# A change to a kernel

A Trainium2 kernel in raw Bass. Each change is traced through the code before it is run; then its result is given, and at the end why.

## The kernel

This version passes the check below. Parts that the changes do not touch are left out, as marked.

~~~python
from contextlib import ExitStack
import concourse.bass as bass
from concourse import mybir
ALU = mybir.AluOpType
ACT = mybir.ActivationFunctionType
F32 = mybir.dt.float32
BF16 = mybir.dt.bfloat16
I32 = mybir.dt.int32
X = mybir.AxisListType.X
P = 128
NODES = 6250
EDGES = 200000
D = 256
HEADS = 8
DH = D // HEADS
KC = D // P
# ... lines 17 to 27 left out
STEPS = BATCH // 2
DEPTH = 3
RING_STEPS = DEPTH * STEPS
LAG = 2 * STEPS
W = HEADS + D
HOLD = VC * P // BATCH
ROWTAB = 2 * HEADS * (BATCH + 1) + 2 * BATCH + P
BIG = 1.0e30
SB = 7
ST = BLOCKS // SB
EXPERTS = 8
HID = 512
HC = HID // P
EPS = 1e-5
TOP = 2
PAIR = 2 * P
PAIRS = -(-(ROWS * TOP + EXPERTS * (PAIR - 1)) // PAIR)
PAIRS = PAIRS - 1 if ROWS * TOP + EXPERTS * (PAIR - 1) < PAIRS * PAIR else PAIRS
PLACES = 2 * PAIRS
NOWHERE = 1 << 20
SCALE = float(DH) ** -0.5
assert ST * SB == BLOCKS and VISITS % (2 * BATCH) == 0 and D == HEADS * DH
class Core:
    def __init__(self, nc, stack):
        self.nc = nc
        self.stack = stack
    def sem(self, name):
        return self.stack.enter_context(self.nc.semaphore(name))
def wait_here(eng, core):
    eng.sem_inc(core.waited, 1)
def need(eng, sem, count):
    if not isinstance(count, int) or count > 0:
        eng.wait_ge(sem, count)
def rounds(eng, first, second):
    first(0)
    first(1)
    second(0)
    with eng.Fori(0, ST - 2) as i:
        first(i + 2)
        second(i + 1)
    second(ST - 1)
def tensors(nc, stack):
    def sb(name, shape, dt):
        return stack.enter_context(nc.sbuf_tensor(name, shape, dt))
    def ps(name, shape, dt):
        return stack.enter_context(nc.psum_tensor(name, shape, dt))
    return sb, ps
def phase_prepare(nc, core, d):
    NB1 = BLOCKS + 1
    full = TILES // P * P // P
    left = TILES - full * P
    HALF = GROUPS // 2
    with ExitStack() as st:
        sb, ps = tensors(nc, st)
        diag = sb("p_diag", [P, P], I32)
        iota_i = sb("p_iota_i", [P, P], I32)
        w_rows = sb("p_w_rows", [P, 4 * KC, D], F32)
# ... lines 85 to 91 stand in the diff
        rstd = sb("p_rstd", [P, 2, SB], F32)
        xhT = sb("p_xhT", [P, 3, KC, P], F32)
        kv = sb("p_kv", [P, SB, 2 * D], F32)
        first = sb("r_first", [P, full + 1], I32)
        firstf = sb("r_firstf", [P, full + 1], F32)
        bound_i = sb("r_bound_i", [P, NB1], I32)
        bound = sb("r_bound", [P, NB1], F32)
        visit_i = sb("r_visit_i", [P, VC], I32)
        visit = sb("r_visit", [P, VC], F32)
        below = sb("r_below", [P, NB1, full + 1], F32)
        cnt = sb("r_cnt", [P, NB1], F32)
        T = sb("r_T", [P, NB1], F32)
        size = sb("r_size", [P, BLOCKS], F32)
        size_i = sb("r_size_i", [P, BLOCKS], I32)
        size_q = sb("r_size_q", [P, BLOCKS], I32)
        one = sb("r_one", [P, BLOCKS], F32)
        gend = sb("r_gend", [P, BLOCKS], F32)
        v0 = sb("r_v0", [P, BLOCKS], F32)
        rel = sb("r_rel", [P, BLOCKS], F32)
        steps = sb("r_steps", [P, 3, BLOCKS], F32)
        ge = sb("r_ge", [P, VC, BLOCKS], F32)
        tmp = sb("r_tmp", [P, VC, BLOCKS], F32)
        vb = sb("r_vb", [P, VC], F32)
        vt = sb("r_vt", [P, VC], F32)
        vend = sb("r_vend", [P, VC], F32)
        ok = sb("r_ok", [P, VC], F32)
        tile_i = sb("r_tile_i", [P, VC], I32)
        rows = sb("r_rows", [P, VC, 2 * P], I32)
        src_f = sb("r_src_f", [P, VC, P], F32)
        loc_f = sb("r_loc_f", [P, VC, P], F32)
        dst_f = sb("r_dst_f", [P, VC, P], F32)
        inside, below_end = rows[:, :, 0:P].bitcast(F32), rows[:, :, P:2 * P].bitcast(F32)
        begins = sb("r_begins", [P, VC, P + 1], F32)
        ends = sb("r_ends", [P, VC, 3], F32)
        before = sb("r_before", [1, 3], F32)
        block_i = sb("r_block_i", [P, VC], I32)
        meta = sb("r_meta", [P, HOLD, 2 * BATCH], I32)
        this = sb("r_this", [BATCHES, BATCH, 3], F32)
        prev = sb("r_prev", [BATCHES, BATCH, 3], F32)
        enter = sb("r_enter", [BATCHES, BATCH + 1], F32)
        many = sb("r_many", [BATCHES, BATCH], F32)
        going = sb("r_going", [BATCHES, 1], F32)
        through = sb("r_through", [BATCHES, 2, BATCH], F32)
        table = sb("r_table", [BATCHES, ROWTAB], F32)
        same = sb("r_same", [1, GROUPS], F32)
        tp = [ps(f"p_tp{i}", [P, 512], F32) for i in range(2)]
# ... lines 138 to 146 stand in the diff
        iotas, first_in, step, cnt_ps, tile_ready = (core.sem("r_" + n) for n in
                                                     ("iotas", "first_in", "step", "cnt_ps", "tile_ready"))
        rows_in, meta_tp, meta_used, split = (core.sem("r_" + n) for n in ("rows_in", "meta_tp", "meta_used", "split"))
# ... lines 150 to 165 stand in the diff
                pool.iota(diag[:, :], pattern=[[1, P]], base=0, channel_multiplier=-1).then_inc(iota_done, 1)
                pool.iota(iota_i[:, :], pattern=[[1, P]], base=0, channel_multiplier=0).then_inc(iota_done, 1)
                pool.memset(first[:, :], 1 << 20).then_inc(padded, 1)
                pool.iota(bound_i[:, :], pattern=[[P, NB1]], base=0, channel_multiplier=0).then_inc(iotas, 1)
                pool.iota(visit_i[:, :], pattern=[[P, VC]], base=0, channel_multiplier=1).then_inc(iotas, 1)
                pool.memset(core.acc[:, 0:W], 0.0)
                pool.memset(core.acc[:, W:].rearrange("p (n w) -> p n w", w=W)[:, :, 0:HEADS], 0.0)
                last_row = pool.to_reg(PAD_TILE)
                pool.wait_ge(tile_ready, 1)
                for c in range(VC):
                    pool.indirect_dma_start(rows[:, c, :], None, d["edges"],
                                            bass.IndirectOffsetOnAxis(ap=tile_i[:, c:c + 1], axis=0),
# ... lines 178 to 188 stand in the diff
                    sp.dma_start(visits, ends[:, :, :]).then_inc(ends_out, 16)
                    sp.dma_start(d["ends_table"][0:1, :], before[:, :]).then_inc(ends_out, 16)
                    sp.dma_start(d["block_table"].rearrange("(c p) -> p c", p=P).unsqueeze(2),
                                 block_i[:, :].unsqueeze(2), allow_slow_non_contiguous=True).then_inc(ends_out, 16)
                    sp.dma_start(d["begins_table"].rearrange("(c p) e -> p c e", p=P), begins[:, :, :]
                                 ).then_inc(begins_out, 16)
                def tables_back():
                    sp.wait_ge(ends_out, 48)
                    sp.dma_start(this[:, :, :], d["ends_table"][1:VISITS + 1, :]
                                 .rearrange("(b v) k -> b v k", v=BATCH)).then_inc(ends_in, 16)
                    sp.dma_start(prev[:, :, :], d["ends_table"][0:VISITS, :]
                                 .rearrange("(b v) k -> b v k", v=BATCH)).then_inc(ends_in, 16)
                    sp.dma_start(core.block_of[:, :].unsqueeze(2),
                                 d["block_table"][0:VISITS].rearrange("(o g v) -> o g v", o=1, v=GV)[:, :, 0:1],
                                 allow_slow_non_contiguous=True).then_inc(ends_in, 16)
                    sp.wait_ge(meta_used, 2 * VC)
                    sp.dma_start(d["meta_table"], meta[:, :, :].rearrange("p b k -> p (b k)")).then_inc(begins_out, 16)
# ... lines 206 to 212 stand in the diff
                             dst_first[0:full * P, :].rearrange("(p c) o -> p c o", c=full),
# ... lines 214 to 227 stand in the diff
                        tables_back()
                    if n == 44:
                        row_table()
                sp.wait_ge(begins_out, 48)
                sp.wait_ge(ends_in, 48)
                sp.wait_ge(wff_out, 16)
                for j in range(SB):
                    sp.wait_ge(kv_out[j], 16 * ST)
            @block.vector
            def _(dve):
                done = [0]
                chain = core.sem("r_chain")
                def then(ins):
                    done[0] += 1
                    ins.then_inc(chain, 1)
# ... lines 243 to 252 stand in the diff
                        if t >= 2:
                            dve.wait_ge(s["std"], t - 1)
                        dve.bn_aggr(mv[:, t % 2, j, :], stats[:, t % 2, j, :]).then_inc(s["mv"], 1)
                def invert(t):
                    dve.wait_ge(s["std"], t + 1)
                    dve.reciprocal(rstd[:, t % 2, :], std[:, t % 2, :]).then_inc(s["rstd"], 1)
# ... lines 259 to 265 stand in the diff
                    dve.wait_ge(s["qkvp"], n + 1)
                    if n >= SB:
                        dve.wait_ge(kv_out[n % SB], 16 * (n // SB))
                    if n == 0:
                        dve.wait_ge(b_in, 16)
                    dve.tensor_tensor(core.acc[:, (n + 1) * W + HEADS:(n + 2) * W], qp[n % 2][:, 0:D],
                                      b_qkv[:, 0:D], ALU.add)
                    dve.tensor_tensor(kv[:, n % SB, :], qp[n % 2][:, D:3 * D], b_qkv[:, D:3 * D],
                                      ALU.add).then_inc(s["qkv"], 1)
                def count_tiles():
                    dve.wait_ge(iotas, 2)
                    dve.wait_ge(first_in, 32)
                    dve.tensor_copy(bound[:, :], bound_i[:, :])
                    dve.tensor_copy(visit[:, :], visit_i[:, :])
                    dve.memset(one[:, :], 1.0)
                    then(dve.tensor_copy(firstf[:, :], first[:, :]))
                    then(dve.tensor_tensor(below[:, :, :], firstf[:, :].unsqueeze(1).to_broadcast([P, NB1, full + 1]),
                                           bound[:, :].unsqueeze(2).to_broadcast([P, NB1, full + 1]), ALU.is_lt))
                    dve.tensor_reduce(cnt[:, :], below[:, :, :], X, ALU.add).then_inc(step, 1)
                def group_sizes():
                    dve.wait_ge(cnt_ps, 1)
                    then(dve.tensor_scalar(T[:, :], sums_ps[:, 0:NB1], -1.0, 0.0, ALU.add, ALU.max))
                    then(dve.tensor_tensor(size[:, :], T[:, 1:NB1], T[:, 0:BLOCKS], ALU.subtract))
                    then(dve.tensor_scalar(size_i[:, :], size[:, :], float(GV), None, ALU.add))
                    then(dve.tensor_scalar(size_q[:, :], size_i[:, :], GV.bit_length() - 1, None,
                                           ALU.arith_shift_right))
                    then(dve.tensor_copy(size[:, :], size_q[:, :]))
                    then(dve.tensor_tensor_scan(gend[:, :], one[:, :], size[:, :], 0.0, ALU.mult, ALU.add))
                def visit_starts():
                    then(dve.tensor_tensor(v0[:, :], gend[:, :], size[:, :], ALU.subtract))
                    then(dve.tensor_scalar(v0[:, :], v0[:, :], float(GV), None, ALU.mult))
                    then(dve.tensor_tensor(rel[:, :], T[:, 0:BLOCKS], v0[:, :], ALU.subtract))
                    dve.memset(steps[:, 0, 0:1], 0.0)
                    dve.memset(steps[:, 0, 1:BLOCKS], 1.0)
                    dve.tensor_copy(steps[:, 1, 0:1], rel[:, 0:1])
                    dve.tensor_tensor(steps[:, 1, 1:BLOCKS], rel[:, 1:BLOCKS], rel[:, 0:BLOCKS - 1], ALU.subtract)
                    dve.tensor_copy(steps[:, 2, 0:1], T[:, 1:2])
                    dve.tensor_tensor(steps[:, 2, 1:BLOCKS], T[:, 2:NB1], T[:, 1:BLOCKS], ALU.subtract)
                    then(dve.tensor_tensor(ge[:, :, :], visit[:, :].unsqueeze(2).to_broadcast([P, VC, BLOCKS]),
                                           v0[:, :].unsqueeze(1).to_broadcast([P, VC, BLOCKS]), ALU.is_ge))
                def look_up(n):
                    out = (vb, vt, vend)[n]
                    then(dve.tensor_tensor(tmp[:, :, :], ge[:, :, :],
                                           steps[:, n, :].unsqueeze(1).to_broadcast([P, VC, BLOCKS]), ALU.mult))
                    then(dve.tensor_reduce(out[:, :], tmp[:, :, :], X, ALU.add))
                def tiles_of_visits():
                    then(dve.tensor_tensor(vt[:, :], vt[:, :], visit[:, :], ALU.add))
                    then(dve.tensor_tensor(ok[:, :], vt[:, :], vend[:, :], ALU.is_le))
                    then(dve.tensor_scalar(vt[:, :], vt[:, :], -float(PAD_TILE), None, ALU.add))
                    then(dve.tensor_tensor(vt[:, :], vt[:, :], ok[:, :], ALU.mult))
                    then(dve.tensor_copy(block_i[:, :], vb[:, :]))
                    dve.tensor_scalar(vb[:, :], vb[:, :], float(P), None, ALU.mult)
                    dve.tensor_scalar(tile_i[:, :], vt[:, :], float(PAD_TILE), None, ALU.add).then_inc(tile_ready, 1)
# ... lines 319 to 378 left out
                dve.wait_ge(iota_done, 2)
                dve.tensor_scalar(core.ident[:, :], diag[:, :], 0.0, None, ALU.is_equal).then_inc(ident_done, 1)
                dve.tensor_copy(core.iota_bf[:, :], iota_i[:, :])
                dve.memset(core.ones[:, :], 1.0)
                dve.memset(core.eps[:, :], EPS).then_inc(ident_done, 1)
                moments(0, range(SB))
                aggregate(0)
                invert(0)
                normalize(0, range(SB))
                count_tiles()
                for n in range(BLOCKS):
                    t, j = n // SB, n % SB
                    if t + 1 < ST:
                        if j < 3:
                            moments(t + 1, ((0, 1, 2), (3, 4), (5, 6))[j])
                        if j == 2:
                            aggregate(t + 1)
                        if j == 3:
                            invert(t + 1)
                        if j >= 3:
                            normalize(t + 1, ((0, 1), (2, 3), (4, 5), (6,))[j - 3])
                    biased(n)
                    if n == 0:
                        group_sizes()
                    if n == 1:
                        visit_starts()
                    if 2 <= n < 5:
                        look_up(n - 2)
                    if n == 5:
                        tiles_of_visits()
                    if n == 16:
                        read_rows()
                    if 17 <= n < 24:
                        locals_of((2 * (n - 17), 2 * (n - 17) + 1))
                    if n == 24:
                        inside_low()
                    if n == 25:
                        inside_high()
                    if n == 26:
                        inside_both()
                    if n == 27:
                        masked()
                    if n == 28:
                        unmasked()
                    if n == 29:
                        boundaries()
                    if n == 30:
                        penalties()
                    if n == 42:
                        same_blocks()
                        entering()
                    if n == 43:
                        row_tables()
            @block.tensor
            def _(pe):
                def turn(n):
                    t, j = n // SB, n % SB
                    pe.wait_ge(s["xh"], n + 1)
# ... lines 437 to 443 stand in the diff
                    pe.wait_ge(s["xhT"], n + 1)
                    if n >= 2:
                        pe.wait_ge(s["qkv"], n - 1)
                    for lo, hi in ((0, 512), (512, 768)):
                        for k in range(KC):
                            mm = pe.matmul(qp[n % 2][:, lo:hi], xhT[:, n % 3, k, :], wqkvT[:, k, lo:hi],
                                           start=(k == 0), stop=(k == KC - 1))
                    mm.then_inc(s["qkvp"], 1)
                def turn_meta(c):
                    pe.wait_ge(split, c + 1)
                    if c >= 1:
                        pe.wait_ge(meta_used, 2 * c)
                    pe.transpose(meta_ps[:, 0, :], src_f[:, c, :], core.ident[:, :])
                    pe.transpose(meta_ps[:, 1, :], loc_f[:, c, :], core.ident[:, :]).then_inc(meta_tp, 1)
                def keep_row(h):
                    if h == 0:
                        pe.wait_ge(same_ready, 1)
                    else:
                        pe.wait_ge(keep_used, 1)
# ... lines 463 to 473 stand in the diff
                    if n + 1 < BLOCKS:
                        turn(n + 1)
                    project(n)
                    if n == 0:
# ... lines 478 to 492 stand in the diff
                        act.wait_ge(s["rstd"], t - 1)
                    act.activation(std[:, t % 2, :], mv[:, t % 2, :, 1], ACT.Sqrt, bias=core.eps[:, :]
                                   ).then_inc(s["std"], 1)
                def copy_turned(n):
                    act.wait_ge(s["tp"], n + 1)
                    if n >= 3:
                        act.wait_ge(s["qkvp"], n - 2)
                    act.copy(xhT[:, n % 3, :, :], tp[n % 2][:, 0:2 * P].rearrange("p (k e) -> p k e", k=KC)
                             ).then_inc(s["xhT"], 1)
                def copy_meta(c):
                    act.wait_ge(meta_tp, c + 1)
                    batches = meta[:, c * P // BATCH:(c + 1) * P // BATCH, :]
                    act.copy(batches[:, :, 0:BATCH], meta_ps[:, 0, :].rearrange("p (b v) -> p b v", v=BATCH)
                             ).then_inc(meta_used, 1)
                    act.copy(batches[:, :, BATCH:].bitcast(F32),
                             meta_ps[:, 1, :].rearrange("p (b v) -> p b v", v=BATCH)).then_inc(meta_used, 1)
                def copy_keep(h):
# ... lines 510 to 523 stand in the diff
                        copy_meta(n - 18)
                    if 43 <= n < 45:
                        copy_keep(n - 43)
def batches(eng, body, total, after, before=2, unroll=2):
    loops = (total - before - 2) // unroll
    def peeled(B):
        body(lambda k, off=0: k * B + off, B // unroll, B % unroll, B)
    for B in range(before):
        peeled(B)
    with eng.Fori(0, loops) as i:
        for c in range(unroll):
            body(lambda k, off=0: i * (unroll * k) + ((before + c) * k + off), i + before // unroll, c, None)
    for B in range(before + unroll * loops, total + after):
        peeled(B)
def has(B, n, off):
    return B is None or 0 <= STEPS * B + n + off < STEPS * BATCHES
def phase_attention(nc, core, d):
    SPAN = HEADS * (BATCH + 1)
    with ExitStack() as st:
        sb, ps = tensors(nc, st)
        kv_ring = sb("a_kv_ring", [P, 2 * RING_STEPS, 2 * D], F32)
        onehot = sb("a_onehot", [P, RING_STEPS, 2, P], F32)
        onehotT = sb("a_onehotT", [P, 2, 2, P], F32)
        meta = sb("a_meta", [P, DEPTH, 2 * BATCH], I32)
        begins = sb("a_begins", [P, DEPTH, P + 1], F32)
        rows = sb("a_rows", [1, DEPTH, ROWTAB], F32)
        prod = sb("a_prod", [P, 2, 2 * D], F32)
        att = sb("a_att", [P, DEPTH, BATCH * HEADS], F32)
        fwd = sb("a_fwd", [P, P], F32)
        segmax = sb("a_segmax", [P, P], F32)
        diff = sb("a_diff", [P, P], F32)
        ends = sb("a_ends", [1, 2, SPAN], F32)
        chain = sb("a_chain", [1, 2, SPAN], F32)
        carry = sb("a_carry", [1, 2, P], F32)
        drop = sb("a_drop", [1, 2, HEADS], F32)
        factor = sb("a_factor", [P, DEPTH, HEADS], F32)
        tp = [ps(f"a_tp{i}", [P, 512], F32) for i in range(2)]
        q_edge = [ps(f"a_q_edge{i}", [P, 2 * D], F32) for i in range(3)]
        total = ps("a_total", [P, 512], F32)
        turn = ps("a_turn", [P, 512], F32)
        p_ps = ps("a_p", [P, 512], F32)
        FIRST, LAST, CARRY, SCALES = P, 2 * P, 3 * P, 3 * P + 2
        back = turn[:, P:2 * P]
        row_in = [core.sem(f"a_row_in{i}") for i in range(RING_STEPS)]
        meta_in = [core.sem(f"a_meta_in{i}") for i in range(DEPTH)]
        begins_in = [core.sem(f"a_begins_in{i}") for i in range(DEPTH)]
        rows_in = [core.sem(f"a_rows_in{i}") for i in range(DEPTH)]
        apart, onehot_done, tp_done, onehotT_done, q_edge_done, prod_done, att_done, pv_done, mm_done = (
            core.sem("a_" + n) for n in ("apart", "onehot", "tp", "onehotT", "q_edge", "prod", "att", "pv", "mm"))
        kept = core.sem("a_kept")
        turned, segmax_done, ends_turned, ends_done, carry_done, carried, diff_scans, diff_done, diff_turned = (
            core.sem("a_" + n) for n in ("turned", "segmax", "ends_turned", "ends", "carry", "carried", "diff_scans",
                                         "diff", "diff_turned"))
        p_ready, p_done, own, scaled = (core.sem("a_" + n) for n in ("p_ready", "p", "own", "scaled"))
        ends_cleared = core.sem("a_ends_cleared")
        OWN = 5
        with nc.Block() as block:
            @block.sync
            def _(sp):
# ... lines 583 to 596 left out
            def _(pool):
# ... lines 598 to 611 left out
            def _(dve):
# ... lines 613 to 634 left out
                def maxima(at, rounds, c, n, B):
# ... lines 636 to 638 left out
                    pen, row = begins[:, c, :], rows[:, c, :]
                    owned = lambda k: at(OWN, k - OWN)
                    if n == 1:
                        need(dve, turned, at(1))
                        need(dve, begins_in[c], 16 * (rounds + 1))
                        in_visit_scans(pen, turn[:, 0:P], owned(1)).then_inc(segmax_done, 1)
                    elif n == 3:
# ... lines 646 to 648 left out
                        dve.tensor_tensor_scan(chain[:, 0, :], row[:, 0:SPAN], ends[:, 0, :], -BIG, ALU.add, ALU.max)
                        dve.tensor_tensor_scan(chain[:, 1, :][:, ::-1], row[:, SPAN:2 * SPAN][:, ::-1],
# ... lines 651 to 655 left out
                        for way, first in ((0, 0), (1, 1)):
                            enter = row[:, 2 * SPAN + way * BATCH:2 * SPAN + (way + 1) * BATCH]
# ... lines 658 to 701 left out
            def _(pe):
                def turn_one_hots(at, c, n, B, ahead):
# ... lines 704 to 708 left out
                    for u in range(2):
                        mm = pe.transpose(tp[s % 2][:, u * P:(u + 1) * P], onehot[:, (c * STEPS + s) % RING_STEPS, u, :],
                                          core.ident[:, :])
                    mm.then_inc(tp_done, 1)
                def expand_queries(at, c, n, B, ahead):
# ... lines 714 to 719 left out
                    for u in range(2):
                        mm = pe.matmul(q_edge[(c * STEPS + s) % 3][:, u * D:(u + 1) * D], onehotT[:, s % 2, u, :],
                                       core.acc[:, bass.ds(blk * W + (W + HEADS), D)], start=True, stop=True)
                    mm.then_inc(q_edge_done, 1)
                def sum_values(at, c, n, B):
# ... lines 725 to 733 left out
                    for u in range(2):
                        mm = pe.matmul(total[:, 0:W], onehot[:, slot, u, :],
                                       kv_ring[:, 2 * slot + u, D - HEADS:2 * D], start=False, stop=True,
                                       skip_group_check=True)
                    mm.then_inc(mm_done, 1)
                def maxima(at, c, n, B):
# ... lines 740 to 742 left out
                    if n == 0:
                        need(pe, att_done, at(STEPS))
                        need(pe, p_done, at(1, -1))
                        pe.transpose(turn[:, 0:P], att[:, c, :], core.ident[:, :]).then_inc(turned, 1)
                    elif n == 2:
                        need(pe, segmax_done, at(1))
                        pe.transpose(turn[0:1, FIRST:FIRST + P], segmax[:, 0:1], core.ident[:, :])
                        pe.transpose(turn[0:1, LAST:LAST + P], segmax[:, P - 1:P], core.ident[:, :]
                                     ).then_inc(ends_turned, 1)
                    elif n == 4:
                        need(pe, carry_done, at(1))
                        for way in range(2):
                            pe.transpose(turn[:, CARRY + way:CARRY + way + 1], carry[0:1, way, :],
                                         core.ident[0:1, 0:1])
                        pe.matmul(turn[:, SCALES:SCALES + HEADS], rows[0:1, c, 2 * SPAN + 2 * BATCH:], drop[0:1, 1, :],
                                  start=True, stop=True).then_inc(carried, 1)
                    elif n == 6:
                        need(pe, diff_done, at(1))
                        pe.transpose(back, diff[:, :], core.ident[:, :]).then_inc(diff_turned, 1)
# ... lines 762 to 767 left out
                pe.matmul(total[:, 0:W], core.ident[:, :], core.acc[:, 0:W], start=True, stop=True)
# ... lines 769 to 777 left out
            def _(act):
                def copy_turned(at, c, n, B, ahead):
# ... lines 780 to 784 left out
                    act.copy(onehotT[:, s % 2, :, :], tp[s % 2][:, 0:2 * P].rearrange("p (u e) -> p u e", u=2)).then_inc(onehotT_done, 1)
# ... lines 786 to 808 left out
                def keep_total(at, n, B):
                    if has(B, n, -LAG - 1):
# ... lines 811 to 813 left out
                        act.copy(core.acc[:, bass.ds(blk * W, W)], total[:, 0:W])
# ... lines 815 to 817 left out
                def copy_ends(at, n, B):
# ... lines 819 to 824 left out
                    act.copy(run[:, :, 1:BATCH + 1], turn[0:1, LAST:LAST + P].rearrange("o (v h) -> o h v", h=HEADS))
                    act.copy(rear[:, :, 0:BATCH], turn[0:1, FIRST:FIRST + P].rearrange("o (v h) -> o h v", h=HEADS)
# ... lines 827 to 856 left out
def phase_node(nc, core, d):
    with ExitStack() as st:
        sb, ps = tensors(nc, st)
        inv_l = sb("n_inv_l", [P, 2, SB, HEADS], F32)
        x_t = sb("n_x", [P, SB, D], F32)
# ... lines 862 to 865 left out
        stats = sb("n_stats", [P, 2, SB, 6], F32)
# ... lines 867 to 872 left out
        wffT = sb("n_wffT", [P, KC, D], F32)
# ... lines 874 to 877 left out
        x_in, z_out = core.sem("n_x_in"), core.sem("n_z_out")
        par_in = core.sem("n_par_in")
        names = ("lmax", "inv_l", "xb", "o", "o_tp", "oT", "yp", "y1", "stats", "mv", "std", "rstd", "ln",
                 "z_tp", "xnT", "lp", "logits")
        s = {n: core.sem("n_s_" + n) for n in names}
        def overlapped(eng, later):
            later(0, first=True)
            later(1)
            with eng.Fori(0, ST - 4) as i:
                later(i + 2)
            later(ST - 2, before_last=True)
            later(ST - 1, last=True)
        def free_slot(eng, sem, n, j):
            need(eng, sem, n if j == 0 else n - 1)
        def y1_at(n):
            return core.acc[:, bass.ds(n * W + HEADS, D)]
        with nc.Block() as block:
            @block.sync
            def _(sp):
                sp.dma_start(b_ff[:, :], d["b_ff"].partition_broadcast(P)).then_inc(par_in, 16)
                sp.dma_start(br[:, :], d["br"].partition_broadcast(P)).then_inc(par_in, 16)
                sp.dma_start(wffT[:, :, :], d["wff_table"]).then_inc(par_in, 16)
# ... lines 900 to 904 left out
                def weights():
                    sp.dma_start(core.w1[:, :, :, :], d["W1"].rearrange("e (k p) h -> p e k h", p=P)
                                 ).then_inc(core.w_in, 16)
                    sp.dma_start(core.w2[:, :, :, :], d["W2"].rearrange("e (c p) o -> p e c o", p=P)
                                 ).then_inc(core.w_in, 16)
                    sp.dma_start(core.b2[:, :], d["b2"]).then_inc(core.w_in, 16)
                    sp.dma_start(core.b1_rows[:, :], d["b1"].rearrange("e (c p) -> (e c) p", p=P)
                                 ).then_inc(core.w_in, 16)
                def first(t):
                    need(sp, s["y1"], t * SB)
                    sp.dma_start(x_t[:, :, :], d["x"][bass.ds(t * SB * P, SB * P), :]
                                 .rearrange("(j p) c -> p j c", p=P)).then_inc(x_in, 16)
# ... lines 917 to 925 left out
                sp.wait_ge(core.w_in, 64)
            @block.gpsimd
            def _(pool):
                pool.wait_ge(par_in, 16 * (4 + 2 * KC))
                def first(t):
# ... lines 931 to 938 left out
                    for j in range(SB):
                        pool.wait_ge(x_in, 16 * (t + 1))
                        pool.tensor_tensor(x_t[:, j, :], x_t[:, j, :], b_ff[:, :], ALU.add).then_inc(s["xb"], 1)
                rounds(pool, first, lambda t: None)
            @block.vector
            def _(dve):
# ... lines 945 to 951 left out
                def outputs(t):
                    for j in range(SB):
# ... lines 954 to 957 left out
                        dve.tensor_tensor(y1_at(n), yp[j % 2][:, 0:D], x_t[:, j, :], ALU.add).then_inc(s["y1"], 1)
                def layernorm(t, r):
                    for j in range(SB):
# ... lines 961 to 966 left out
                        dve.bn_stats(stats[:, r, j, :], ln[:, 0, j, :] if r else y1_at(n)).then_inc(s["stats"], 1)
                    for j in range(SB):
                        dve.wait_ge(s["stats"], (2 * t + r) * SB + j + 1)
                        wait_here(dve, core)
                        dve.bn_aggr(mv[:, r, j, :], stats[:, r, j, :]).then_inc(s["mv"], 1)
# ... lines 972 to 1001 left out
                logits(ST - 1)
            @block.scalar
            def _(act):
                act.wait_ge(par_in, 16 * (4 + 2 * KC))
                def turned_outputs(t):
                    for j in range(SB):
# ... lines 1008 to 1010 left out
                        act.copy(oT[:, j, :, :], o_tp[j % 2][:, :, 0:P]).then_inc(s["oT"], 1)
                def roots(t, r):
                    act.wait_ge(s["mv"], (2 * t + r + 1) * SB)
                    need(act, s["rstd"], 2 * t + r - 1)
                    act.activation(std[:, r, :], mv[:, r, :, 1], ACT.Sqrt, bias=core.eps[:, :]).then_inc(s["std"], 1)
# ... lines 1016 to 1024 left out
                def later(t, first=False, last=False, before_last=False):
                    if not first:
                        turned_rows(t - 1)
                    roots(t, 0)
                    if not last:
                        turned_outputs(t + 1)
                    roots(t, 1)
                turned_outputs(0)
                overlapped(act, later)
                turned_rows(ST - 1)
            @block.tensor
            def _(pe):
                pe.wait_ge(par_in, 16 * (4 + 2 * KC))
                def project(t):
                    for j in range(SB):
# ... lines 1040 to 1042 left out
                        for k in range(KC):
                            mm = pe.transpose(o_tp[j % 2][:, k, 0:P], o[:, j, k * P:(k + 1) * P], core.ident[:, :])
                        mm.then_inc(s["o_tp"], 1)
                    for j in range(SB):
# ... lines 1047 to 1049 left out
                        for k in range(KC):
                            mm = pe.matmul(yp[j % 2][:, 0:D], oT[:, j, k, :], wffT[:, k, :], start=(k == 0),
                                           stop=(k == KC - 1))
                        mm.then_inc(s["yp"], 1)
                def route(t):
                    for j in range(SB):
# ... lines 1056 to 1058 left out
                        for k in range(KC):
                            mm = pe.transpose(z_tp[j % 2][:, k, 0:P], ln[:, 1, j, k * P:(k + 1) * P],
                                              core.ident[:, :])
                        mm.then_inc(s["z_tp"], 1)
                    for j in range(SB):
# ... lines 1064 to 1066 left out
                        for k in range(KC):
                            mm = pe.matmul(lp[:, j * EXPERTS:(j + 1) * EXPERTS], xnT[:, j, k, :], wr[:, k, :], start=(k == 0),
                                           stop=(k == KC - 1))
                        mm.then_inc(s["lp"], 1)
# ... lines 1071 to 1077 left out
                route(ST - 1)
def phase_gate(nc, core, d):
    NE, COLS = BLOCKS * EXPERTS, SB * TOP
    with ExitStack() as st:
        sb, ps = tensors(nc, st)
        iota = sb("g_iota", [P, EXPERTS], I32)
        diag = sb("g_diag", [P, P], I32)
        node = sb("g_node", [P, BLOCKS], I32)
        before = sb("g_before", [P, P], BF16)
# ... lines 1087 to 1112 left out
        tp = [ps(f"g_tp{i}", [P, 512], F32) for i in range(2)]
# ... lines 1114 to 1117 left out
        iota_done, chain, diff_done, e2_done, w_now_done, tp_done, wT_done, bp_done, y_done, b1_done = (
            core.sem("g_" + n) for n in ("iota", "chain", "diff", "e2", "w_now", "tp", "wT", "bp", "y", "b1"))
        either_done, sums_done, empty_done, out_done, place_done, staged, scattered = (
            core.sem("g_" + n) for n in ("either", "sums", "empty", "out", "place", "staged", "scattered"))
        def over_experts(a):
            return a.unsqueeze(2).to_broadcast([P, BLOCKS, EXPERTS])
        def in_rounds(eng, body):
            body(0)
            with eng.Fori(0, ST - 1) as i:
                body(i + 1)
        with nc.Block() as block:
            @block.gpsimd
            def _(pool):
                pool.iota(iota[:, :], pattern=[[-1, EXPERTS]], base=EXPERTS, channel_multiplier=0
                          ).then_inc(iota_done, 1)
                pool.iota(diag[:, :], pattern=[[1, P]], base=0, channel_multiplier=-1).then_inc(iota_done, 1)
                pool.iota(node[:, :], pattern=[[P, BLOCKS]], base=0, channel_multiplier=1).then_inc(iota_done, 1)
# ... lines 1135 to 1152 left out
                pool.wait_ge(scattered, 16 * COLS * ST)
            @block.sync
            def _(sp):
# ... lines 1156 to 1164 left out
                with sp.Fori(0, ST) as t:
                    outputs(t)
                sp.wait_ge(out_done, 16 * (ST + 1))
            @block.scalar
            def _(act):
                act.wait_ge(b1_done, 1)
                act.copy(core.b1[:, :], b1_tp[:, 0:EXPERTS * HC])
                act.wait_ge(diff_done, 1)
                act.activation(e2[:, :], diff[:, :], ACT.Exp).then_inc(e2_done, 1)
                def body(t):
                    for j in range(SB):
# ... lines 1176 to 1178 left out
                        act.copy(wT[:, j, :], tp[j % 2][0:EXPERTS, 0:P]).then_inc(wT_done, 1)
                in_rounds(act, body)
            @block.tensor
            def _(pe):
                pe.transpose(b1_tp[:, 0:EXPERTS * HC], core.b1_rows[:, :],
                             core.ident[0:EXPERTS * HC, 0:EXPERTS * HC]).then_inc(b1_done, 1)
# ... lines 1185 to 1188 left out
                def body(t):
                    for j in range(SB):
# ... lines 1191 to 1193 left out
                        pe.transpose(tp[j % 2][0:EXPERTS, 0:P], w_now[:, j, :], core.ident[:, :]
# ... lines 1195 to 1203 left out
            def _(dve):
# ... lines 1205 to 1214 left out
                dve.wait_ge(iota_done, 3)
                dve.tensor_scalar(before[:, :], diag[:, :], 0.0, None, ALU.is_gt)
                then(dve.tensor_copy(rank[:, :], iota[:, :]))
# ... lines 1218 to 1280 left out
def phase_experts(nc, core, d):
    with ExitStack() as st:
        sb, ps = tensors(nc, st)
# ... lines 1284 to 1290 left out
        tp = ps("e_tp", [P, KC, PAIR], F32)
        hp = [ps(f"e_hp{i}", [P, 512], F32) for i in range(HC)]
        yp = [ps(f"e_yp{i}", [P, 512], F32) for i in range(2)]
        places_in, rows_in, zeroed, staged_in, staged_out, tp_done, xnT_done, hp_done, gelu_done, yp_done, y_done, added = (
            core.sem("e_" + n) for n in ("places_in", "rows_in", "zeroed", "staged_in", "staged_out", "tp", "xnT", "hp",
                                         "gelu", "yp", "y", "added"))
        with nc.Block() as block:
            @block.sync
            def _(sp):
# ... lines 1300 to 1303 left out
            def _(pool):
# ... lines 1305 to 1340 left out
            def _(dve):
                dve.sem_inc(y_done, 2)
                dve.wait_ge(places_in, 16)
                def turn(at):
                    need(dve, tp_done, at(1, 2))
                    need(dve, hp_done, at(HC, HC))
                    for k in range(KC):
                        ins = dve.tensor_scalar(xnT[:, k, :], tp[:, k, :], core.gamma[:, k:k + 1],
# ... lines 1349 to 1363 left out
            def _(pe):
                pe.sem_inc(yp_done, 1)
                def turn(T):
                    need(pe, rows_in, (T + 1) * 32)
                    need(pe, xnT_done, T)
                    for half in range(2):
                        for k in range(KC):
                            mm = pe.transpose(tp[:, k, half * P:(half + 1) * P], rows[:, half, k * P:(k + 1) * P],
                                              core.ident[:, :])
                    mm.then_inc(tp_done, 1)
                turn(0)
                for e in range(EXPERTS):
                    lo = pe.value_load(core.pair_bounds[0:1, e:e + 1], min_val=0, max_val=PAIRS - 1)
                    hi = pe.value_load(core.pair_bounds[0:1, e + 1:e + 2], min_val=1, max_val=PAIRS)
                    with pe.Fori(lo, hi) as T:
                        turn(T + 1)
                        pe.wait_ge(xnT_done, T + 1)
                        for c in range(HC):
                            pe.wait_ge(gelu_done, T * HC + c + 1)
                            for k in range(KC):
                                mm = pe.matmul(hp[c][:, 0:PAIR], core.w1[:, e, k, c * P:(c + 1) * P], xnT[:, k, :],
                                               start=(k == 0), stop=(k == KC - 1))
                            mm.then_inc(hp_done, 1)
                        for half in range(2):
                            pe.wait_ge(y_done, T * 2 + half + 1)
                            for c in range(HC):
                                if half == 0:
                                    pe.wait_ge(gelu_done, T * HC + c + 1 + HC)
                                mm = pe.matmul(yp[half][:, 0:D], hT[:, c, half * P:(half + 1) * P],
                                               core.w2[:, e, c, :], start=(c == 0), stop=(c == HC - 1))
                            mm.then_inc(yp_done, 1)
            @block.scalar
            def _(act):
# ... lines 1397 to 1407 left out
def build(nc, d):
    with ExitStack() as st:
        core = Core(nc, st)
        sb, ps = tensors(nc, st)
        core.ident = sb("ident", [P, P], F32)
        core.iota_bf = sb("iota_bf", [P, P], BF16)
        core.ones = sb("ones", [P, P], F32)
        core.eps = sb("eps", [P, 1], F32)
        core.w_in = core.sem("w_in")
        core.waited = core.sem("waited")
        core.acc = sb("acc", [P, (BLOCKS + 1) * W], F32)
        with ExitStack() as edge_life:
            sbe, _ = tensors(nc, edge_life)
# ... lines 1421 to 1424 left out
        core.w1 = sb("w1", [P, EXPERTS, KC, HID], F32)
        core.w2 = sb("w2", [P, EXPERTS, HC, D], F32)
        core.b1 = sb("b1", [P, EXPERTS * HC], F32)
        core.gamma = sb("gamma", [P, KC], F32)
        core.beta = sb("beta", [P, KC], F32)
        core.pair_bounds = sb("pair_bounds", [P, EXPERTS + 1], I32)
        with ExitStack() as gate_life:
            sbg, _ = tensors(nc, gate_life)
# ... lines 1433 to 1440 left out
def dram_tables(nc, d):
    for name, shape, dt in (("kv_table", (ROWS, 2 * D), F32), ("z_table", (ROWS, D), F32),
                            ("place_table", (P * PLACES, 2), I32), ("ends_table", (VPAD + 1, 3), F32),
                            ("begins_table", (VPAD, P + 1), F32), ("row_table", (BATCHES, ROWTAB), F32),
                            ("wff_table", (P, KC, D), F32), ("block_table", (VPAD,), I32), ("meta_table", (P, HOLD * 2 * BATCH), I32)):
        d[name] = nc.dram_tensor(name, shape, dt).ap()
_WEIGHTS = {"W_qkv": "L0_gnn_W_qkv", "b_qkv": "L0_gnn_b_qkv", "W_ff": "L0_gnn_W_ff", "b_ff": "L0_gnn_b_ff",
            "gamma": "L0_ffn_gamma", "beta": "L0_ffn_beta", "Wr": "L0_ffn_Wr", "br": "L0_ffn_br",
            "W1": "L0_ffn_W1", "b1": "L0_ffn_b1", "W2": "L0_ffn_W2", "b2": "L0_ffn_b2"}
def kernel(**inputs):
# ... lines 1451 to 1457 left out
    edges[0, :EDGES] = inputs["src"]
    edges[1, :EDGES] = inputs["dst"]
# ... lines 1460 to 1471 left out
~~~

## The check

Each version is built for the chip and then run in the instruction-level simulator with its race detector on. The run must end, and the outputs must be finite and agree with the reference within bounds. A version can fail by a data race, a semaphore race, a deadlock, NaN or inf, wrong values, a read of memory that it has not written, or a refusal by the build. The simulator fills memory that was never written with NaN and refuses most reads of bytes that still belong to an earlier tile. The race detector takes semaphore waits and drains, with what follows from them, as order. Queue order serves between TensorE's matmuls and transposes, except in the row-tile case below; on another engine it does not order a compute instruction's write after an earlier compute instruction's read, whatever the distance. It also counts as data races, when nothing orders them, two engines on one PSUM bank and 32-partition quadrant, reads included; two matmuls from different row tiles of one tiling mode into one bank and quadrant; and two Pool instructions in which different Q7 cores both read or both write the same 16 partitions, the cores being counted from each operand's start partition. A wait on an engine's compute instruction covers its earlier compute instructions. Most reads of SBUF or PSUM bytes last written under another tensor's name are refused, padding included.

## Change 1, to the kernel above

~~~diff
--- before.py
+++ after.py
@@ -85,7 +85,7 @@
         wffT = sb("p_wffT", [P, KC, D], F32)
         wqkvT = sb("p_wqkvT", [P, KC, 3 * D], F32)
         b_qkv = sb("p_b_qkv", [P, 3 * D], F32)
-        x_t = sb("p_x_t", [P, 2, SB, D], F32)
+        x_t = sb("p_x_t", [P, 3, SB, D], F32)
         stats = sb("p_stats", [P, 2, SB, 6], F32)
         mv = sb("p_mv", [P, 2, SB, 2], F32)
         std = sb("p_std", [P, 2, SB], F32)
@@ -138,9 +138,9 @@
         qp = [ps(f"p_qp{i}", [P, 1024], F32) for i in range(2)]
         sums_ps = ps("r_sums_ps", [P, 512], F32)
         meta_ps = ps("r_meta_ps", [P, 4, P], F32)
-        iota_done, ident_done, w_in, b_in, wt_done, wt_used, wff_out = (
-            core.sem("p_" + n) for n in ("iota", "ident", "w_in", "b_in", "wt", "wt_used", "wff_out"))
-        x_in = [core.sem(f"p_x_in{i}") for i in range(2)]
+        iota_done, ident_done, w_in, wff_in, b_in, wt_done, wt_used, wff_out = (
+            core.sem("p_" + n) for n in ("iota", "ident", "w_in", "wff_in", "b_in", "wt", "wt_used", "wff_out"))
+        x_in = [core.sem(f"p_x_in{i}") for i in range(3)]
         kv_out = [core.sem(f"p_kv_out{j}") for j in range(SB)]
         names = ("stats", "mv", "std", "rstd", "xh", "tp", "xhT", "qkvp", "qkv")
         s = {n: core.sem("p_s_" + n) for n in names}
@@ -150,16 +150,16 @@
         padded, ends_ready, ends_out, ends_in, begins_out, table_ready = (core.sem("r_" + n) for n in (
             "padded", "ends_ready", "ends_out", "ends_in", "begins_out", "table_ready"))
         same_ready, keep_done, keep_used = (core.sem("r_" + n) for n in ("same_ready", "keep", "keep_used"))
-        def weight_chunks():
-            for c in range(3 * KC):
-                for k in range(KC):
-                    yield w_rows[:, c, k * P:(k + 1) * P], wqkvT[:, k, c * P:(c + 1) * P]
-            for c in range(KC):
-                for k in range(KC):
-                    yield w_rows[:, 3 * KC + c, k * P:(k + 1) * P], wffT[:, k, c * P:(c + 1) * P]
+        WT = 3 * KC * KC
+        WTF = KC * KC
+        def qkv_chunk(n):
+            c, k = n // KC, n % KC
+            return w_rows[:, c, k * P:(k + 1) * P], wqkvT[:, k, c * P:(c + 1) * P]
+        def ff_chunk(n):
+            c, k = n // KC, n % KC
+            return w_rows[:, 3 * KC + c, k * P:(k + 1) * P], wffT[:, k, c * P:(c + 1) * P]
         def turned(n):
             return qp[n // 2 % 2][:, n % 2 * 512:n % 2 * 512 + P]
-        WT = 4 * KC * KC
         with nc.Block() as block:
             @block.gpsimd
             def _(pool):
@@ -178,11 +178,6 @@
                                             bounds_check=last_row, oob_is_err=False).then_inc(rows_in, 16)
             @block.sync
             def _(sp):
-                def load_x(t):
-                    if t >= 2:
-                        sp.wait_ge(s["tp"], (t - 1) * SB)
-                    sp.dma_start(x_t[:, t % 2, :, :], d["x"][t * SB * P:(t + 1) * SB * P, :]
-                                 .rearrange("(j p) c -> p j c", p=P)).then_inc(x_in[t % 2], 16)
                 def tables():
                     sp.wait_ge(ends_ready, 1)
                     visits = d["ends_table"][1:VPAD + 1, :].rearrange("(c p) k -> p c k", p=P)
@@ -206,7 +201,8 @@
                 def row_table():
                     sp.wait_ge(table_ready, 1)
                     sp.dma_start(d["row_table"], table[:, :]).then_inc(begins_out, 16)
-                load_x(0)
+                sp.dma_start(x_t[:, 0, :, :], d["x"][0:SB * P, :].rearrange("(j p) c -> p j c", p=P)
+                             ).then_inc(x_in[0], 16)
                 dst_first = d["edges"][:, P:P + 1]
                 sp.wait_ge(padded, 1)
                 sp.dma_start(first[:, 0:full].unsqueeze(2),
@@ -214,14 +210,12 @@
                              allow_slow_non_contiguous=True).then_inc(first_in, 16)
                 sp.dma_start(first[0:left, full:full + 1], dst_first[full * P:TILES, :],
                              allow_slow_non_contiguous=True).then_inc(first_in, 16)
-                load_x(1)
-                sp.wait_ge(wt_used, WT)
-                sp.dma_start(d["wff_table"], wffT[:, :, :]).then_inc(wff_out, 16)
                 for n in range(BLOCKS):
                     sp.wait_ge(s["qkv"], n + 1)
                     sp.dma_start(d["kv_table"][n * P:(n + 1) * P, :], kv[:, n % SB, :]).then_inc(kv_out[n % SB], 16)
-                    if n % SB == SB - 1 and n // SB + 2 < ST:
-                        load_x(n // SB + 2)
+                    if n == 7:
+                        sp.wait_ge(wt_used, WT + WTF)
+                        sp.dma_start(d["wff_table"], wffT[:, :, :]).then_inc(wff_out, 16)
                     if n == 33:
                         tables()
                     if n == 38:
@@ -243,10 +237,10 @@
                     dve.wait_ge(chain, done[0])
                 def moments(t, js):
                     for j in js:
-                        dve.wait_ge(x_in[t % 2], 16 * (t // 2 + 1))
+                        dve.wait_ge(x_in[t % 3], 16 * (t // 3 + 1))
                         if t >= 2:
                             dve.wait_ge(s["mv"], (t - 1) * SB)
-                        dve.bn_stats(stats[:, t % 2, j, :], x_t[:, t % 2, j, :]).then_inc(s["stats"], 1)
+                        dve.bn_stats(stats[:, t % 2, j, :], x_t[:, t % 3, j, :]).then_inc(s["stats"], 1)
                 def aggregate(t):
                     for j in range(SB):
                         dve.wait_ge(s["stats"], t * SB + j + 1)
@@ -259,7 +253,7 @@
                 def normalize(t, js):
                     for j in js:
                         dve.wait_ge(s["rstd"], t + 1)
-                        row = x_t[:, t % 2, j, :]
+                        row = x_t[:, t % 3, j, :]
                         dve.tensor_scalar(row, row, mv[:, t % 2, j, 0:1], rstd[:, t % 2, j:j + 1], ALU.subtract,
                                           ALU.mult).then_inc(s["xh"], 1)
                 def biased(n):
@@ -437,7 +431,7 @@
                     if n >= 2:
                         pe.wait_ge(s["xhT"], n - 1)
                     for k in range(KC):
-                        mm = pe.transpose(tp[n % 2][:, k * P:(k + 1) * P], x_t[:, t % 2, j, k * P:(k + 1) * P],
+                        mm = pe.transpose(tp[n % 2][:, k * P:(k + 1) * P], x_t[:, t % 3, j, k * P:(k + 1) * P],
                                           core.ident[:, :])
                     mm.then_inc(s["tp"], 1)
                 def project(n):
@@ -463,11 +457,11 @@
                     pe.matmul(sums_ps[:, 0:HALF], core.ones[0:1, :], same[:, h * HALF:(h + 1) * HALF],
                               start=True, stop=True).then_inc(keep_done, 1)
                 pe.wait_ge(ident_done, 2)
-                pe.wait_ge(w_in, 32)
-                for n, (src, _) in enumerate(weight_chunks()):
+                pe.wait_ge(w_in, 16)
+                for n in range(WT):
                     if n >= 4:
                         pe.wait_ge(wt_used, n - 3)
-                    pe.transpose(turned(n), src, core.ident[:, :]).then_inc(wt_done, 1)
+                    pe.transpose(turned(n), qkv_chunk(n)[0], core.ident[:, :]).then_inc(wt_done, 1)
                 turn(0)
                 pe.wait_ge(wt_used, WT)
                 for n in range(BLOCKS):
@@ -478,15 +472,28 @@
                         pe.wait_ge(step, 1)
                         pe.matmul(sums_ps[:, 0:NB1], core.ones[:, :], cnt[:, :], start=True, stop=True
                                   ).then_inc(cnt_ps, 1)
+                    if 4 <= n < 4 + WTF:
+                        if n == 4:
+                            pe.wait_ge(wff_in, 16)
+                        else:
+                            pe.wait_ge(wt_used, WT + n - 4)
+                        pe.transpose(meta_ps[:, 2 + n % 2, :], ff_chunk(n - 4)[0], core.ident[:, :]).then_inc(wt_done, 1)
                     if 18 <= n < 18 + VC:
                         turn_meta(n - 18)
                     if 43 <= n < 45:
                         keep_row(n - 43)
             @block.scalar
             def _(act):
+                def load_x(t):
+                    if t >= 3:
+                        act.wait_ge(s["tp"], (t - 2) * SB)
+                    act.dma_start(x_t[:, t % 3, :, :], d["x"][t * SB * P:(t + 1) * SB * P, :]
+                                  .rearrange("(j p) c -> p j c", p=P)).then_inc(x_in[t % 3], 16)
                 act.dma_start(w_rows[:, 0:3 * KC, :], d["W_qkv"].rearrange("(c p) k -> p c k", p=P)).then_inc(w_in, 16)
-                act.dma_start(w_rows[:, 3 * KC:, :], d["W_ff"].rearrange("(c p) k -> p c k", p=P)).then_inc(w_in, 16)
                 act.dma_start(b_qkv[:, :], d["b_qkv"].partition_broadcast(P)).then_inc(b_in, 16)
+                load_x(1)
+                act.dma_start(w_rows[:, 3 * KC:, :], d["W_ff"].rearrange("(c p) k -> p c k", p=P)).then_inc(wff_in, 16)
+                load_x(2)
                 def roots(t):
                     act.wait_ge(s["mv"], (t + 1) * SB)
                     if t >= 2:
@@ -510,14 +517,19 @@
                     act.wait_ge(keep_done, h + 1)
                     act.copy(core.keep[:, h * HALF:(h + 1) * HALF], sums_ps[:, 0:HALF]).then_inc(keep_used, 1)
                 act.wait_ge(ident_done, 2)
-                for n, (_, dst) in enumerate(weight_chunks()):
+                roots(0)
+                for n in range(WT):
                     act.wait_ge(wt_done, n + 1)
-                    act.copy(dst, turned(n)).then_inc(wt_used, 1)
-                roots(0)
+                    act.copy(qkv_chunk(n)[1], turned(n)).then_inc(wt_used, 1)
                 copy_turned(0)
                 for n in range(BLOCKS):
                     if n + 1 < BLOCKS:
                         copy_turned(n + 1)
+                    if n % SB == SB - 1 and 3 <= n // SB + 3 < ST:
+                        load_x(n // SB + 3)
+                    if 4 <= n < 4 + WTF:
+                        act.wait_ge(wt_done, WT + n - 3)
+                        act.copy(ff_chunk(n - 4)[1], meta_ps[:, 2 + n % 2, :]).then_inc(wt_used, 1)
                     if n % SB == 2 and n // SB + 1 < ST:
                         roots(n // SB + 1)
                     if 18 <= n < 18 + VC:
~~~

### Trace

1. The diff, in order.
- `x_t` goes from 2 to 3 slots of [SB, D].
- Semaphore `wff_in` is split from `w_in`, and `x_in` has 3 entries.
- `weight_chunks` becomes `qkv_chunk`/`ff_chunk`, with `WT = 3*KC*KC` and `WTF = KC*KC`.
- SP loses `load_x`, keeps a plain load of tile 0, and moves the `wff_table` store to n == 7.
- DVE and PE index `x_t` by `t % 3`.
- PE transposes 12 QKV chunks up front into `qp`, and 4 W_ff chunks at n = 4..7 into `meta_ps[:, 2 + n % 2]`.
- ACT issues x tiles 1..6, runs `roots(0)` before the weight copies, and copies the W_ff chunks at n = 4..7.

2. Sizes. KC = 2, so WT = 12 and WTF = 4. SB = 7; 6250 nodes in 128-row blocks give BLOCKS = 49 and ST = 7. `x_t` grows by 7·256·4 = 7168 bytes per partition. BATCH*HEADS matches P in the attention code, so BATCH = 16, and `locals_of` covers 14 chunks, so VC = 14. On those values the large tensors of this phase (`acc` 52800, `x_t` 21504, `kv`, `rows` and `meta` 14336 each, the rest smaller) come to about 187 KiB. The Trainium skill (SBUF) gives about 208 KiB usable. `kv_ring` alone is 96 KiB in the attention phase, whose total on the same values is larger than this one. Space is not in doubt.

3. Can a load overwrite an x slot still being read? `load_x(t)` for t >= 3 waits `s["tp"] >= (t - 2) * SB`. Tile 3 enters slot 0 after tp >= 7, when PE has transposed blocks 0..6, which are all of tile 0. Tile 4 needs 14, and tile 6 needs 28 while overwriting tile 3 (blocks 21..27). The DVE `bn_stats` and `normalize` of those rows precede PE through `xh`, which `turn` waits on. The slot is free each time.

4. Do the `x_in` counts match? Slot 0 receives tiles 0, 3 and 6, awaited as 16, 32 and 48; slot 1 receives 1 and 4; slot 2 receives 2 and 5. Could tile 3's partial increments satisfy the wait for tile 0? Tile 3 is issued only after tp >= 7, which follows DVE's waits at 16. Two in-flight DMAs sharing a semaphore would be the hazard the Trainium skill (DMA) describes, but here they never overlap, even though SP issues tile 0 and ACT issues tile 3.

5. Do the loads arrive without a cycle? ACT issues tile 3 at n = 6, after `copy_turned(7)` has already waited for tp >= 8, so the wait of 7 passes. The others come at n = 13, 20 and 27; the guard `n // SB + 3 < ST` stops at tile 6. DVE first wants tile 3 at n = 14, and tiles 1 and 2, issued in the ACT preamble, at n = 0 and n = 7. ACT may start a DMA, since its queue is one of the HWDGE issuers. Every x load is awaited by DVE in `moments`, `b_in` by DVE and `wff_in` by PE, so none is left outstanding.

6. `roots(0)` before the weights: does it wait on something behind the weights? It needs mv >= 7. DVE produces that from x tile 0 and iotas alone, after `ident_done`. `core.eps` is written before the second `ident_done`, for which ACT waits first. DVE then needs std for `invert(0)`, which now arrives earlier. PE can fill four `turned` positions and pauses at `wt_used` until ACT reaches its copies. No cycle.

7. QKV chunks. For n = 4..11, PE waits `wt_used >= n - 3`, meaning the copy four chunks earlier; `turned` rotates over four 512-float banks, so the wait frees exactly that bank. Chunk order and destinations equal the old generator's: n = 11 gives c = 5, k = 1. `project(0)` follows `wait_ge(wt_used, WT)` at 12, which covers all `wqkvT` writes and the last ACT reads of `qp`.

8. W_ff chunks and the `meta_ps` bank. The tensor is 4·128·4 = 2048 bytes, one bank, so slots 2 and 3 are not independent of each other. Does PE write one while ACT reads the other?
- n = 4: PE waits `wff_in` 16, writes slot 2, and wt_done becomes 13; ACT waits WT + 1 = 13, copies, and wt_used becomes 13.
- n = 5: PE waits wt_used 13, writes slot 3; ACT waits 14.
- n = 6: PE waits 14 and reuses slot 2; ACT waits 15.
- n = 7: PE waits 15; ACT waits 16 and brings wt_used to 16.
Each write follows the previous copy's completion, so writes and reads alternate strictly.

9. The first `turn_meta` at n = 18 writes slot 0 of the same bank without naming the n = 7 copy. Is that copy behind it? ACT issues `copy_turned(9)` after it, and PE's `project(9)` waits xhT >= 10; that wait covers ACT's earlier compute instructions. Closed by `pe.wait_ge(s["xhT"], n + 1)`.

10. `ff_chunk(n - 4)`: c runs over 0 and 1, so `w_rows` row 6 + c is at most 7 of 8, and `wffT[:, k, c*P:(c+1)*P]` covers all four quarters. PE's source is loaded under the `wff_in` wait at n = 4. These are fp32 transposes into fp32 PSUM, evacuated by ACT into SBUF, both legal. No partial accumulation shares the bank.

11. Could SP's wait of 16 at n == 7 stall the kv stores into a cycle? By then SP has stored block 7. DVE can run through `biased(14)`, which needs `kv_out[0] >= 32`; `biased(15)` is the first to need SP's n = 8. The n = 7 W_ff transpose needs PE to have passed `turn(8)` and `project(7)`, hence xh 9, and qkv 6. `normalize(1)` supplies xh 9 by DVE n = 4, and `roots(1)` still runs at ACT n = 2, ahead of every W_ff wait. SP is released. `wffT` is complete at wt_used 16, and `sp.wait_ge(wff_out, 16)` still closes the store.

12. Remaining readers: `turn` uses `t % 3` with t = n // SB, matching the producers, and `stats`, `mv`, `std` and `rstd` keep `t % 2` with their old waits. PE turns block n + 1 of tile 1 from n = 6, from slot 1, which `normalize(1)` filled by DVE n = 6. The two extra semaphores stay under the 256 on the core, of which some are reserved.

13. The riskiest new access is the shared `meta_ps` bank. It is closed by `pe.wait_ge(wt_used, WT + n - 4)` within the chunks and by the xhT wait before `turn_meta`. The three-slot ring is closed by `(t - 2) * SB`. No fault was found, so the forecast is a pass.

Verdict before the run: it passes the check (chance of passing: 93 in 100).

### Result

The version passed the check. It also gave the right result on a Trainium2 chip.

## Why change 1 passed

A near version failed with a data race:

~~~text
PsumBankConflict: PSUM bank conflict (core 0): PE WRITE(r_meta_ps) and the earlier Activation READ(r_meta_ps) both use PSUM bank 7, partitions 0-31, and nothing orders them: the earlier instruction is Activation instruction #26 and engine PE is only synchronized with Activation instructions through #25.
Prior Instruction I-1535 : ACT TensorCopy wait:S[p_wt]>=13 out=[dt.float32@p_wffT_set:[[512, 128], [1, 128]]] in=[dt.float32@r_meta_ps_set+256:[[512, 128], [1, 128]]]  update:S[p_wt_used]++1
[cut]
~~~

From that version to this one:

~~~diff
--- before.py
+++ after.py
@@ -476,6 +476,6 @@
                         if n == 4:
                             pe.wait_ge(wff_in, 16)
-                        if n >= 6:
-                            pe.wait_ge(wt_used, WT + n - 5)
+                        else:
+                            pe.wait_ge(wt_used, WT + n - 4)
                         pe.transpose(meta_ps[:, 2 + n % 2, :], ff_chunk(n - 4)[0], core.ident[:, :]).then_inc(wt_done, 1)
                     if 18 <= n < 18 + VC:
~~~

The likeliest break was the reuse of `meta_ps` for the W_ff chunks at n = 4..7. `meta_ps` is `[P, 4, P]` in fp32, 2048 bytes per partition, so slots 2 and 3 share one PSUM bank. Alternating `2 + n % 2` therefore separates addresses, not banks. By the PSUM page of the Trainium skill and the stated check, a TensorE write and a ScalarE read of one bank and quadrant must be ordered.

The kept line is `pe.wait_ge(wt_used, WT + n - 4)`: 13 at n = 5, 14 at n = 6, 15 at n = 7. Each transpose waits for the copy just before it.

The near version waited `WT + n - 5`, and only for `n >= 6`. At n = 5 it had no wait on `wt_used`. Its message names ACT #26, the copy that waits `p_wt` 13 and reads `r_meta_ps` at +256, which is slot 2, the n = 4 chunk. The PE instruction is not named; it must be the n = 5 transpose into slot 3, since the n = 4 transpose precedes that copy and the n = 6 one waits for `wt_used` 13, which that copy brings. Of ACT's instructions, `project(5)` waits only for `copy_turned(5)`, which ACT issues before that copy; this fits PE being synchronized only through #25.

Later use of slots 0 and 1 by `turn_meta` is ordered by `project(9)`, whose xhT wait of 10 follows the n = 7 copy.

The trace in hindsight. Step 8 decided it: it saw that 2048 bytes make one bank and ran the waits of 13, 14 and 15 against the ACT waits of 13 to 16. Step 9 closed the handover to `turn_meta`.



Step 2's space sum leaned on inferred BATCH and VC and on sizes in left-out lines; the build accepted the version, which settles that space suffices but not the 187 KiB figure. The run also settles the doubts of steps 5, 6 and 11 about a cycle among the ACT loads, `roots(0)` and the SP store at n == 7. The chip result is given separately as right.

To carry over. When new work alternates two slots of a PSUM tensor, compute whether the slots share a 2 KiB bank and quadrant; if they do and the copies come between the writes, as here, each TensorE write must be ordered after the copy immediately before it, not only after the one that last used the same slot.
